# A change to a kernel

A Trainium2 kernel in raw Bass. Each change is traced through the code before it is run; then its result is given, and at the end why.

## The inputs

The reference program's inputs, by name, type and shape:

~~~text
x: float32 [10000, 512]
src: int32 [2500]
dst: int32 [2500]
edge_attr_8: float32 [2500, 8]
edge_weight: float32 [2500]
node_vec: float32 [10000]
L0_gnn_ln_g: float32 [512]
L0_gnn_ln_b: float32 [512]
L0_gnn_Wq: float32 [512, 512]
L0_gnn_bq: float32 [512]
L0_gnn_Wk: float32 [512, 512]
L0_gnn_bk: float32 [512]
L0_gnn_Wv: float32 [512, 512]
L0_gnn_bv: float32 [512]
L0_gnn_W1: float32 [512, 512]
L0_gnn_b1: float32 [512]
L0_gnn_W2: float32 [512, 512]
L0_gnn_b2: float32 [512]
L0_ffn_Wr: float32 [512, 4]
L0_ffn_br: float32 [4]
L0_ffn_Wgate: float32 [4, 512, 4]
L0_ffn_bgate: float32 [4, 4]
L0_ffn_W1: float32 [16, 512, 32]
L0_ffn_W3: float32 [16, 512, 32]
L0_ffn_W2: float32 [16, 32, 512]
L1_gnn_W0_1: float32 [512, 512]
L1_gnn_W1_1: float32 [512, 512]
L1_gnn_b1: float32 [512]
L1_gnn_W0_2: float32 [512, 512]
L1_gnn_W1_2: float32 [512, 512]
L1_gnn_b2: float32 [512]
L1_ffn_router_w: float32 [512, 8]
L1_ffn_w1: float32 [8, 512, 32]
L1_ffn_b1: float32 [8, 32]
L1_ffn_w2: float32 [8, 32, 512]
L1_ffn_b2: float32 [8, 512]
L1_ffn_gamma: float32 [8, 512]
L1_ffn_beta: float32 [8, 512]
~~~

## The kernel

This version passes the check below. Parts that the changes do not touch are left out, as marked.

~~~python
from contextlib import ExitStack
import concourse.bass as bass
from concourse import mybir
F32 = mybir.dt.float32
F32R = mybir.dt.float32r
BF16 = mybir.dt.bfloat16
I32 = mybir.dt.int32
ALU = mybir.AluOpType
ACT = mybir.ActivationFunctionType
X_AXIS = mybir.AxisListType.X
P = 128
D = 512
HALF_P = P // 2
KC = D // P
N = 10000
NG = 20
T = 4
GR = T * P
# ... lines 19 to 27 left out
HEADS = 8
HD = D // HEADS
# ... lines 30 to 32 left out
EXPERTS0 = 16
PER = P // EXPERTS0
XS = 4
SETS = 5
EXPERTS1 = 8
HID1 = 32
LOGITS = 2 * EXPERTS1
# ... lines 40 to 49 left out
def cols(g):
    return slice(0, LAST_COLS if g == NG - 1 else GR)
def hold(eng):
    eng.nop(nofuse=True)
class Steps:
    def __init__(self, eng, sem, base=0):
        self.eng, self.sem, self.base, self.n = eng, sem, base, 0
# ... lines 57 to 60 left out
    def settle(self):
        self.eng.wait_ge(self.sem, self.base + self.n)
    def link(self, ins):
        self(ins)
        self.settle()
class Core:
# ... lines 67 to 70 left out
    def sb(self, name, shape, dt=F32):
        return self.stack.enter_context(self.nc.sbuf_tensor(f"{self.tag}_{name}", shape, dt, side=self.side))
    def ps(self, name):
        return self.stack.enter_context(self.nc.psum_tensor(f"{self.tag}_{name}", [P, D], F32))
    def sem(self, name):
        self.sems.append(self.nc.alloc_semaphore(name=f"{self.tag}_{name}"))
        return self.sems[-1]
# ... lines 78 to 141 left out
QUAD = 32
class Softmax:
# ... lines 144 to 149 left out
        self.mixed = c.sb("mixed", [P, EP], F32R)
# ... lines 151 to 176 left out
    def part(self, v, g, n):
        s, low, up = self.steps, slice(0, P // 2), slice(P // 2, P)
        old, new, scale = self.expo[:, 0, :], self.expo[:, 1, :], self.level[:, 0:GR]
# ... lines 180 to 191 left out
    def high(self, act_, g):
        act_.wait_ge(self.chain, self.STEPS * (g + 1))
        act_.activation(self.mixed[:, g * GR:g * GR + GR], self.expo[:, 1, :], ACT.Copy).then_inc(self.high_made, 1)
    def low(self, v, g):
        v.wait_ge(self.high_made, g + 1)
        for q in (1, 3):
            rows, at = slice(q * QUAD, q * QUAD + QUAD), slice(g * GR, g * GR + GR)
# ... lines 199 to 203 left out
class Early:
# ... lines 205 to 219 left out
    def norm(self, act_, n):
        act_.wait_ge(self.shifted, 2 * n + 2)
        for t in range(T):
            act_.activation(self.x[n][:, t, :], self.x[n][:, t, :], ACT.Identity, bias=self.shift[n][:, t:t + 1],
                            scale=self.gain[n][:, t:t + 1]).then_inc(self.normed, 1)
# ... lines 225 to 248 left out
        k.rows = co.sb("rows", [P, T, D])
# ... lines 250 to 259 left out
def sort_sources(nc, a, k, r, hi, lo, bias, headsel, headsel2):
    with ExitStack() as stack:
# ... lines 262 to 290 left out
        def _(sp):
            sp.dma_start(col["s"][:], a["col_s"]).then_inc(keys_in["s"], 16)
            sp.dma_start(r.row["s"][:], a["key_s"].broadcast_to([P, EP])).then_inc(keys_in["s"], 16)
# ... lines 294 to 304 left out
            sp.dma_start(r.row["d"][:], a["key_d"].broadcast_to([P, EP])).then_inc(keys_in["d"], 16)
# ... lines 306 to 318 left out
        def _(pool):
            pool.iota(numbers[:], pattern=[[2, EP]], base=KEY_BASE + 1, channel_multiplier=0).then_inc(numbered, 1)
            pool.iota(own_numbers[:], pattern=[[2 * P, ET]], base=KEY_BASE, channel_multiplier=2).then_inc(numbered, 1)
# ... lines 322 to 325 left out
            pool.iota(empty_row[:], pattern=[[0, NT]], base=EP, channel_multiplier=1).then_inc(tails_made, 1)
# ... lines 327 to 350 left out
            s.link(pool.affine_select(out=k.ident[:], in_=k.ident[:], compare_op=ALU.not_equal, fill=1.0,
                                      base=0, pattern=[[-1, P]], channel_multiplier=1))
            s.link(pool.affine_select(out=headsel[:], in_=headsel[:], compare_op=ALU.is_ge, fill=0.0, base=0,
                                      pattern=[[P, KC], [-HD, HEADS]], channel_multiplier=1))
            s.link(pool.affine_select(out=headsel[:], in_=headsel[:], compare_op=ALU.is_ge, fill=0.0, base=HD - 1,
                                      pattern=[[-P, KC], [HD, HEADS]], channel_multiplier=-1))
            s.link(pool.affine_select(out=headsel2, in_=headsel2, compare_op=ALU.is_ge, fill=0.0, base=0,
                                      pattern=[[1, D]], channel_multiplier=-HD))
            s.link(pool.affine_select(out=headsel2, in_=headsel2, compare_op=ALU.is_ge, fill=0.0,
                                      base=HD - 1, pattern=[[-1, D]], channel_multiplier=HD))
# ... lines 361 to 364 left out
        def _(v):
# ... lines 366 to 382 left out
            for kc in range(KC):
                v.tensor_copy(b1_wide[:, kc, :], b1_col[:, kc:kc + 1].broadcast_to([P, P])).then_inc(wide_made, 1)
# ... lines 385 to 401 left out
        def _(act_):
# ... lines 403 to 407 left out
            for n in range(3):
                act_.wait_ge(stage_in[n], 16)
                for kc in range(KC):
                    act_.activation(hi[names[n]][:, kc, :], stage[n][:, kc, :], ACT.Copy,
                                    scale=ln_g[:, kc:kc + 1]).then_inc(hi_made, 1)
            act_.wait_ge(split_done, KC)
            act_.wait_ge(bias_done, 1)
            for ic in range(KC):
                act_.wait_ge(w12_done, ic + 1)
                act_.activation(w12[:, ic, :], pw[ic][:], ACT.Copy).then_inc(hi_made, 1)
# ... lines 418 to 438 left out
def project_edges(nc, a, k, stack, r, hi, lo, bias, headsel, headsel2, soft, spreads, value):
    c = Core(nc, stack, "qkv")
    same, rec = k.same, k.rec
    rows, rows_in = r.rows, r.rows_in
# ... lines 443 to 474 left out
        c.sem(n) for n in ("diagonal_made", "diagonal_summed", "flags_ready"))
    slots_out, slots_in = c.sem("slots_out"), c.sem("slots_in")
    repeats_made, repeated, spreads_made, attr_wide = (
        c.sem(n) for n in ("repeats_made", "repeated", "spreads_made", "attr_wide"))
# ... lines 479 to 542 left out
    def statistics0(v, g, x, ts):
        for t in ts:
            v.wait_ge(rows_in[x][t], 16 * g + 16)
            ins = v.bn_stats(st[x][:, t, :], rows[x][:, t, :])
        return ins
    def statistics(v, g, x, first=0):
        s = Steps(v, stats[x], NST * g)
        s.link(statistics0(v, g, x, range(first, T)))
        for t in range(T):
            ins = v.bn_aggr(mv[x][:, t, :], st[x][:, t, :])
# ... lines 553 to 571 left out
    def split_lo(v, g, x, t):
        v.wait_ge(hi_made[x], 4 * g + t + 1)
        v.tensor_tensor(xl[x][:, :, t * P:t * P + P], bank(g, x, t)[:].rearrange("p (c n) -> p c n", n=P),
                        xh[x][:, :, t * P:t * P + P].bitcast(F32), ALU.subtract).then_inc(lo_made[x], 1)
# ... lines 576 to 615 left out
        for cc in range(KC):
# ... lines 617 to 704 left out
    def norm(act_, g, x, t):
        if t == 0:
            act_.wait_ge(stats[x], NST * g + NST)
        act_.activation(rows[x][:, t, :], rows[x][:, t, :], ACT.Identity, bias=shift[x][:, t:t + 1],
                        scale=r2[x][:, t:t + 1]).then_inc(normed[x], 1)
    def split_hi(act_, g, x, t):
        act_.wait_ge(turned[x], 4 * g + t + 1 + 4)
        act_.activation(xh[x][:, :, t * P:t * P + P], bank(g, x, t)[:].rearrange("p (c n) -> p c n", n=P),
                        ACT.Copy).then_inc(hi_made[x], 1)
    @block.scalar
    def _(act_):
        def copy_flags(x, i):
            n = i + EG * "sd".index(x)
            act_.wait_ge(diagonal_summed, n + 1)
            act_.activation(same[x][:, i * GR + 1:(i + 1) * GR + 1], pk[n % 2][:], ACT.Copy).then_inc(flags_ready, 1)
# ... lines 720 to 722 left out
        def w12_split(cc):
            act_.wait_ge(w12_in, 16)
            act_.activation(hi["wq"][:, cc, :], w12[:, cc, :], ACT.Copy).then_inc(w12_high, 1)
# ... lines 726 to 732 left out
        for g in range(EG):
# ... lines 734 to 749 left out
            act_.activation(soft.score[:], p_attr[:], ACT.Copy).then_inc(attr_out, 1)
# ... lines 751 to 857 left out
def aggregate_values(nc, a, k, stack, hi, lo, early, soft, spreads, value):
# ... lines 859 to 867 left out
    spread, weighted, summed, hi_made, lo_made = (c.sem(n) for n in ("spread", "weighted", "summed", "hi_made", "lo_made"))
# ... lines 869 to 872 left out
    def _(v):
        def scan(g, cc):
            n = 4 * g + cc
            v.wait_ge(spread, n + 1)
# ... lines 877 to 881 left out
        def low(g, cc):
            v.wait_ge(hi_made, 4 * g + cc + 1)
            v.tensor_tensor(al[g % 2][:, cc, :], value[:, cc, g * GR + 1:g * GR + GR + 1], ah[g % 2][:, cc, :].bitcast(F32),
                            ALU.subtract).then_inc(lo_made, 1)
# ... lines 886 to 904 left out
        for cc in range(1, KC):
# ... lines 906 to 949 left out
    def _(act_):
        for g in range(EG):
            for cc in range(KC):
# ... lines 953 to 955 left out
                act_.activation(ah[g % 2][:, cc, :], value[:, cc, g * GR + 1:g * GR + GR + 1], ACT.Copy).then_inc(hi_made, 1)
            for n, source, high, _, _ in coming[g - 1:g] if g else ():
                act_.wait_ge(early.weight_in[n], 16)
                for part in range(KC):
                    act_.activation(high[:, part, :], source[:, part, :], ACT.Copy).then_inc(early.weight_high[n], 1)
# ... lines 961 to 983 left out
    def _(pe):
        def spread_weights(g, cc):
# ... lines 986 to 988 left out
            pe.matmul(new[n % 3][:], spreads[0][:, cc * P:cc * P + P], soft.mixed[:, at], start=True, stop=True)
            pe.matmul(old[n % 3][:], spreads[1][:, cc * P:cc * P + P], soft.mixed[:, at], start=True,
                      stop=True).then_inc(spread, 1)
# ... lines 992 to 1000 left out
        for cc in range(KC):
# ... lines 1002 to 1027 left out
def gather_sources(pool, k, stage, source, n):
    pool.indirect_dma_start(k.rows[:, n % T, :], None, source[:, :],
                            bass.IndirectOffsetOnAxis(ap=k.rec["d"][:, n, 0:1], axis=0),
                            bounds_check=NROWS - 1, oob_is_err=False).then_inc(k.rows_in[stage][n % T], 16)
def dense0_phase(nc, a, k, hi, lo, early, w11):
    with ExitStack() as stack:
        c = Core(nc, stack, "d0")
        w = {n: [hi[m], lo[m]] for n, m in (("w1", "wk"), ("w3", "wv"), ("w2", "wq"))}
# ... lines 1036 to 1041 left out
        act_out = c.sb("act_out", [P, 2, GR])
# ... lines 1043 to 1048 left out
        rs = [c.sb("rs0", [P, T]), early.rs1, c.sb("rs2", [P, T])]
        shift = [c.sb("shift0", [P, T]), early.shift1, c.sb("shift2", [P, T])]
# ... lines 1051 to 1073 stand in the diff
        means_made, squares_made = c.sem("means_made"), c.sem("squares_made")
        stats = [c.sem(f"stats{n}") for n in range(3)]
        shift_made = [c.sem(f"shift_made{n}") for n in range(2)]
        dev_made = c.sem("dev_made")
        pow_done = [c.sem(f"pow_done{n}") for n in range(3)]
# ... lines 1079 to 1085 stand in the diff
        route, exp_done, mix_turned, mix_out = (c.sem(n) for n in ("route", "exp_done", "mix_turned", "mix_out"))
        w11_stage = x[1][:].rearrange("p t n -> p (t n)").rearrange("p (c n) -> p c n", c=KC)
# ... lines 1088 to 1094 stand in the diff
            for c_ in range(NG):
                body(0, c_)
        def in_range(i, c_, ahead):
            return not isinstance(i, int) or 0 <= c_ + ahead < NG
        def tile_pairs(rows, b):
            return rows[:].rearrange("p (a b n) -> p a b n", a=2, b=2)[:, :, b, :]
# ... lines 1101 to 1103 left out
        def _(sp):
            sp.sem_inc(y_out[0], 16)
            sp.sem_inc(y_out[1], 16)
            sp.dma_start(rbias[:], a["e_br"].broadcast_to([P, SETS * 4])).then_inc(routed_in, 16)
# ... lines 1108 to 1114 stand in the diff
                for t in range(tiles(g)):
                    sp.wait_ge(y_made, 4 * g + t + 1)
                    sp.dma_start(k.y[ds(g * GR + t * P, P), :], y_place(g, t)).then_inc(y_out[t % 2], 16)
                if in_range(i, c_, XS - 1):
                    load(g + XS, (c_ - 1) % XS)
            sp.dma_start(w2_stage, chunks(a["e_w2"])).then_inc(w2_in, 16)
            load(2, 2)
            sp.wait_ge(w2_low, 1)
            load(3, 3)
            for c_ in range(NG):
                body(0, c_)
                if c_ == NG - 2:
                    sp.dma_start(w11_stage, chunks(a["g_w11"])).then_inc(w11_in, 16)
# ... lines 1128 to 1134 left out
        def _(pool):
            s = Steps(pool, consts)
            def order_constant():
# ... lines 1138 to 1152 stand in the diff
            def gather(g, t):
                pool.wait_ge(x1_made, 4 * g + t + 1)
                gather_values(pool, k, early, g, t)
            def body(i, c_):
                g = i * XS + c_
                if in_range(i, c_, 1) and g:
                    power(g + 1, 1)
                if in_range(i, c_, 2):
                    power(g + 2, 0)
                if in_range(i, c_, -1):
                    power(g - 1, 2)
                if in_range(i, c_, 3):
# ... lines 1165 to 1174 left out
            pool.sem_inc(pow_done[0], 2)
            pool.sem_inc(pow_done[1], 1)
# ... lines 1177 to 1183 stand in the diff
            pool.iota(own_place[:], pattern=[[P, ET]], base=0, channel_multiplier=1).then_inc(place_made, 1)
            pool.wait_ge(place_made, 1)
# ... lines 1186 to 1193 left out
        def statistics(v, g, u, n, first=0):
            s = Steps(v, stats[n], NSTAT * g)
            for t in range(first, tiles(g)):
                ins = v.bn_stats(st[n][:, t, :], x[u][:, t, :])
            s.link(ins)
            hold(v)
            for t in range(tiles(g)):
                ins = v.bn_aggr(mv[n][:, t, :], st[n][:, t, :])
            s.link(ins)
# ... lines 1203 to 1205 left out
        def _(v):
            v.sem_inc(hidden, 2)
            v.sem_inc(x2_made, 2)
            v.sem_inc(hl_made, 2)
# ... lines 1210 to 1218 stand in the diff
                if in_range(i, c_, -1):
                    v.wait_ge(x0_normed, 4 * g)
# ... lines 1221 to 1231 left out
            def front1_begin(i, c_, t):
                g = i * XS + c_
                if t == 0:
                    v.wait_ge(x1_made, 4 * g + tiles(g) + 4)
                    if in_range(i, c_, -1):
# ... lines 1237 to 1245 left out
            def low(g, n, t):
                bank = turn_bank[t] if g == 0 else ptr
                v.wait_ge(xh_made, 4 * g + t + 1)
                v.tensor_tensor(xl[n][:, :, t * P:t * P + P], bank[:].rearrange("p (c n) -> p c n", n=P),
                                xh[n][:, :, t * P:t * P + P].bitcast(F32), ALU.subtract).then_inc(xl_made, 1)
            def scale_up(g, cc):
                h = act_out[:, cc % 2, cols(g)]
                v.wait_ge(tanh_done, 4 * g + cc + 1)
                v.scalar_tensor_tensor(h, h, 1.0, pa[cc % 2][:, cols(g)], ALU.add, ALU.mult).then_inc(gated, 1)
# ... lines 1255 to 1257 left out
            def scale_gate(g, cc):
                h = act_out[:, cc % 2, cols(g)]
# ... lines 1260 to 1268 stand in the diff
                v.tensor_tensor(x[u][:, t, :], x[u][:, t, :], val[:, t, :], ALU.add).then_inc(x1_made, 1)
            def low_hidden(g, cc):
# ... lines 1271 to 1273 left out
                v.tensor_tensor(hl[:, cc, cols(g)], act_out[:, cc % 2, cols(g)], hh[:, cc, cols(g)].bitcast(F32),
                                ALU.subtract)\
# ... lines 1276 to 1282 left out
            def back_mean(i, c_):
                g = i * XS + c_
                v.wait_ge(x2_made, 4 * g + tiles(g) + 2)
                if in_range(i, c_, -1):
# ... lines 1287 to 1291 left out
            def back_variance(i, c_):
                g = i * XS + c_
                v.wait_ge(squares_made, 4 * g + tiles(g))
                if in_range(i, c_, -1):
# ... lines 1296 to 1302 left out
            def routing(g, between):
                s = Steps(v, route, NROUTE * g)
                def link(ins):
                    s.link(ins)
                    if s.n in between:
                        between[s.n]()
                        s.settle()
                v.wait_ge(logits_turned, g + 1)
                flat = prob[:].rearrange("p (t s) e -> p t (s e)", t=T)
                turned_ = ptr[:, 0:T * HALF_P].rearrange("p (t n) -> p t n", t=T)
                link(v.tensor_tensor(flat, turned_[:, :, 0:SET4], rbias[:].unsqueeze(1).broadcast_to([P, T, SET4]), ALU.add))
                link(v.tensor_tensor(flat, turned_[:, :, SET4:2 * SET4], flat, ALU.add))
                link(v.tensor_reduce(total[:], prob[:], X_AXIS, ALU.max))
                s(v.tensor_tensor(prob[:], prob[:], total[:].unsqueeze(2).broadcast_to([P, NS, 4]), ALU.subtract))
# ... lines 1317 to 1319 left out
                link(v.tensor_tensor(prob[:], prob[:], total[:].unsqueeze(2).broadcast_to([P, NS, 4]), ALU.mult))
                other = prob[:].unsqueeze(2).broadcast_to([P, NS, 4, 4])
                own = prob[:].unsqueeze(3).broadcast_to([P, NS, 4, 4])
                s(v.tensor_tensor(wins[:], other, own, ALU.is_gt))
                link(v.tensor_tensor(ties[:], other, own, ALU.is_equal))
                link(v.tensor_tensor(ties[:], ties[:], before[:].unsqueeze(1).broadcast_to([P, NS, 4, 4]), ALU.mult))
# ... lines 1326 to 1332 left out
                link(v.tensor_tensor(second[:], second[:], total[:].unsqueeze(2).broadcast_to([P, NS, 4]), ALU.mult))
                link(v.tensor_tensor(prob[:], one_hot[:], second[:], ALU.add))
                link(v.tensor_reduce(total[:], prob[:], X_AXIS, ALU.add))
                link(v.tensor_scalar(total[:], total[:], 1e-9, None, ALU.add))
# ... lines 1337 to 1350 stand in the diff
                    half = slice(2 * n, 2 * n + 2)
                    v.wait_ge(w11_high, 1)
                    v.tensor_tensor(w11[1][:, half, :], w11_stage[:, half, :], w11[0][:, half, :].bitcast(F32), ALU.subtract)\
# ... lines 1354 to 1385 left out
            def body(i, c_):
                g, u, u2, n1 = i * XS + c_, c_ % XS, (c_ + 2) % XS, (c_ + 1) % 2
                front, mid, behind = in_range(i, c_, 2), in_range(i, c_, 1), in_range(i, c_, -1)
                if behind:
                    back_mean(i, c_ - 1)
# ... lines 1391 to 1396 stand in the diff
                if mid:
                    low(g + 1, n1, 1)
# ... lines 1399 to 1403 left out
                if g == 0:
                    v.wait_ge(w2_high, 1)
                    v.tensor_tensor(w["w2"][1][:], w2_stage, w["w2"][0][:].bitcast(F32), ALU.subtract).then_inc(w2_low, 1)
                if behind:
                    back_variance(i, c_ - 1)
# ... lines 1409 to 1414 stand in the diff
                if front:
                    add(g + 2, u2, 0)
                    add(g + 2, u2, 1)
                scale_up(g, 2)
# ... lines 1419 to 1424 stand in the diff
                scale_up(g, 3)
                if front:
                    if tiles(g + 2) == T:
                        add(g + 2, u2, 3)
# ... lines 1429 to 1434 stand in the diff
                if mid:
                    def first_back():
# ... lines 1437 to 1447 left out
            v.sem_inc(stats[0], 2 * NSTAT)
            v.sem_inc(stats[1], NSTAT)
            v.sem_inc(shift_made[0], 4)
            v.sem_inc(shift_made[1], 1)
            constants()
            for t in range(T):
# ... lines 1454 to 1463 stand in the diff
            routing(0, {})
            front1(0, 1)
# ... lines 1466 to 1470 left out
        def _(act_):
            def norm0(g, u, t):
                if t == 0:
                    act_.wait_ge(shift_made[0], 2 * g + 2)
                act_.activation(x[u][:, t, :], x[u][:, t, :], ACT.Identity, bias=shift[0][:, t:t + 1],
                                scale=gain[:, t:t + 1]).then_inc(x0_normed, 1)
            def norm1(g, u):
                act_.wait_ge(shift_made[1], g + 1)
                for t in range(tiles(g)):
                    act_.wait_ge(turned, 4 * g + t + 1)
                    act_.activation(xf[:, t, :], x[u][:, t, :], ACT.Identity, bias=shift[1][:, t:t + 1],
                                    scale=rs[1][:, t:t + 1]).then_inc(x1_normed, 1)
                    if g == 0 and t:
                        high(0, 0, t - 1)
            def high(g, n, t):
                bank = turn_bank[t] if g == 0 else ptr
                act_.wait_ge(turned, 4 * g + t + 1 + 4)
                act_.activation(xh[n][:, :, t * P:t * P + P], bank[:].rearrange("p (c n) -> p c n", n=P), ACT.Copy)\
                    .then_inc(xh_made, 1)
            def tanh(g, cc):
                act_.wait_ge(up_done, 4 * g + cc + 1)
                act_.wait_ge(hl_made, 4 * g + cc + 1)
                act_.activation(act_out[:, cc % 2, cols(g)], pa[cc % 2][:, cols(g)], ACT.Tanh, scale=0.5).then_inc(tanh_done, 1)
            def split(g, cc):
                act_.wait_ge(hidden, 4 * g + cc + 1 + 2)
                if cc == 0:
                    act_.wait_ge(down_done, 4 * g + 4)
                act_.activation(hh[:, cc, cols(g)], act_out[:, cc % 2, cols(g)], ACT.Copy).then_inc(hh_made, 1)
            def logits_copy(g):
                act_.wait_ge(logits_done, g + 1)
                for b in range(2):
                    act_.activation(logit_t[pair_rows[b]].rearrange("p (a n) -> p a n", a=2), tile_pairs(ptr, b)[pair_rows[b]],
                                    ACT.Copy).then_inc(logits_out, 1)
            def softmax_exp(g):
                act_.wait_ge(route, NROUTE * g + 4)
# ... lines 1506 to 1514 stand in the diff
                if in_range(i, c_, -1):
                    act_.wait_ge(squares_made, 4 * g)
# ... lines 1517 to 1519 left out
            def finish(g, u, t):
# ... lines 1521 to 1523 left out
                act_.activation(y[:, t % 2, :], x[u][:, t, :], ACT.Identity, bias=shift[2][:, t:t + 1],
                                scale=rs[2][:, t:t + 1]).then_inc(y_made, 1)
            def body(i, c_):
                g, n1 = i * XS + c_, (c_ + 1) % 2
                u, u1, u2 = (c_ - 1) % XS, (c_ + 1) % XS, (c_ + 2) % XS
                front, mid, behind = in_range(i, c_, 2), in_range(i, c_, 1), in_range(i, c_, -1)
# ... lines 1530 to 1577 left out
            act_.activation(w["w2"][0][:], w2_stage, ACT.Copy).then_inc(w2_high, 1)
            bodies(act_, body)
            act_.wait_ge(w11_in, 16)
            act_.activation(w11[0][:], w11_stage, ACT.Copy).then_inc(w11_high, 1)
# ... lines 1582 to 1585 left out
            for t in range(LAST):
# ... lines 1587 to 1589 left out
                act_.activation(y_place(g, t), x[u][:, t, :], ACT.Identity, bias=shift[2][:, t:t + 1],
                                scale=rs[2][:, t:t + 1]).then_inc(y_made, 1)
        @block.tensor
        def _(pe):
# ... lines 1594 to 1607 stand in the diff
            def logits(g, n):
                pe.wait_ge(xl_made, 4 * g + tiles(g))
                for kc in range(KC):
                    pe.matmul(ptr[:, cols(g)], wr[:, kc, :], xh[n][:, kc, cols(g)], start=kc == 0, stop=False, skip_group_check=True)
                    last = pe.matmul(ptr[:, cols(g)], wr[:, kc, :], xl[n][:, kc, cols(g)], start=False, stop=kc == KC - 1,
                                     skip_group_check=True)
                last.then_inc(logits_done, 1)
            def turn_logits(g):
                pe.wait_ge(logits_out, 2 * g + 2)
                for a_ in range(2):
# ... lines 1618 to 1639 stand in the diff
                    pe.wait_ge(w2_low, 1)
                for cc in ccs:
# ... lines 1642 to 1648 left out
            def body(i, c_):
                g, n, n1 = i * XS + c_, c_ % 2, (c_ + 1) % 2
                mid = in_range(i, c_, 1)
                if g == 0:
                    for cc in range(2):
# ... lines 1654 to 1670 stand in the diff
                    if mid:
                        turn(g + 1, 1)
                    up(g, n, 1, "w3", pc, gate_done)
                if mid:
                    turn(g + 1, 2)
                up(g, n, 2, "w1", pa, up_done)
                if mid and tiles(g + 1) == T:
                    turn(g + 1, 3)
                up(g, n, 2, "w3", pc, gate_done)
                up(g, n, 3, "w1", pa, up_done)
                if mid:
                    logits(g + 1, n1)
                up(g, n, 3, "w3", pc, gate_done)
# ... lines 1684 to 1697 left out
class Beside:
# ... lines 1699 to 1702 left out
    def constants(self, pool):
        pass
# ... lines 1705 to 1712 left out
def messages(nc, k, stage, ahead, source, weight, jobs, table, beside, empty_rows=False):
    with ExitStack() as stack:
# ... lines 1715 to 1717 left out
        rows, rows_in = k.rows, k.rows_in[stage]
# ... lines 1719 to 1721 left out
        ptr = [c.ps(f"ptr{n}") for n in range(2)]
        po = [c.ps(f"po{n}") for n in range(2)]
# ... lines 1724 to 1730 left out
        def _(pool):
# ... lines 1732 to 1735 left out
            beside.constants(pool)
            if empty_rows:
# ... lines 1738 to 1741 left out
                for t in range(T):
                    pool.indirect_dma_start(rows[:, t, :], None, table[:, :],
                                            bass.IndirectOffsetOnAxis(ap=k.slot["d"][:, t:t + 1], axis=0),
                                            bounds_check=EP + P - 1, oob_is_err=False).then_inc(k.rows_in[3][t], 16)
        def copy_row(act_, g, t):
# ... lines 1747 to 1750 left out
            act_.activation(out[:, t % 2, :], po[t % 2][:], ACT.Copy).then_inc(row_out, 1)
        @block.scalar
        def _(act_):
            act_.sem_inc(row_out, 2)
            act_.sem_inc(scaled, 4)
            def scale(g, t):
# ... lines 1757 to 1759 left out
            def high(g, t):
                act_.wait_ge(summed, 4 * g + t + 1 + 4)
                act_.wait_ge(done, 4 * g + t + 1)
                act_.activation(sh[:, t % 2, :], sums[:, t, :], ACT.Copy).then_inc(hi_made, 1)
# ... lines 1764 to 1777 left out
            def split_high(n):
                act_.wait_ge(loaded[n], 16 * KC)
                act_.activation(jobs[n][2][:], jobs[n][1][:], ACT.Copy).then_inc(weight_high, 1)
# ... lines 1781 to 1867 left out
def conv_phase(nc, a, k, prep, w11):
    with ExitStack() as stack:
# ... lines 1870 to 1874 left out
        consts, w12_in, w12_high, w12_low = (c.sem(n) for n in ("consts", "w12_in", "w12_high", "w12_low"))
        y_in = [c.sem(f"y_in{t}") for t in range(T)]
        def spread_loads(sp, n):
            prep.loads(sp, n)
            if n == 13:
                sp.dma_start(diag[:], a["diag"]).then_inc(consts, 16)
                for n in range(2):
                    sp.dma_start(bias[n][:], a[f"g_b{n + 1}"].broadcast_to([P, D])).then_inc(consts, 16)
# ... lines 1883 to 1886 left out
        beside.prefetch, beside.late_loads, beside.zeros, beside.constants = spread_loads, load_rows, prep.zeros, prep.constants
# ... lines 1888 to 1977 left out
        def _(v):
            v.sem_inc(summed, 4)
            v.sem_inc(own_made, 2)
            v.wait_ge(consts, 48)
# ... lines 1982 to 2047 left out
        def _(act_):
            def high(g, t, bank, hi, made, ready):
                act_.wait_ge(ready, 4 * g + t + 1)
                act_.activation(hi[:, t % 2, :], bank[t % 2][:], ACT.Copy).then_inc(made, 1)
            def high_y(g, t):
                act_.wait_ge(y_turned, 4 * g + t + 1 + 4)
                act_.activation(yh[:, t % 2, :], pty[t % 2][:], ACT.Copy).then_inc(yh_made, 1)
# ... lines 2055 to 2063 left out
            act_.activation(yh[:, 0, :], pty[0][:], ACT.Copy).then_inc(yh_made, 1)
# ... lines 2065 to 2070 left out
            for n in range(2):
                act_.activation(w11[0][:, 2 * n:2 * n + 2, :], w12_stage[n], ACT.Copy).then_inc(w12_high, 1)
# ... lines 2073 to 2144 left out
def expert_weights(nc, a, k, c, ci, x):
    x.w1, x.w2t = ([c.sb(f"{n}_{h}", [P, KC, FC1 * P], F32R) for h in ("hi", "lo")] for n in ("w1", "w2t"))
# ... lines 2147 to 2153 left out
    x.spread = c.sb("spread", [P, FC1 * P], F32R)
    x.earlier = c.sb("earlier", [P, EXPERTS1, EXPERTS1])
    w1 = ci.sb("w1", [P, KC, FC1 * P])
# ... lines 2157 to 2169 left out
    arrived, chain, consts, turned, gram_done, square_done, zeroed = (
        ci.sem(n) for n in ("arrived", "chain", "consts", "turned", "gram_done", "square_done", "zeroed"))
# ... lines 2172 to 2174 left out
    def loads(sp, n):
        E1 = EXPERTS1
        if n == 8:
            sp.dma_start(w1[:], chunks(a["f_w1"])).then_inc(arrived, 16)
# ... lines 2179 to 2184 left out
        elif n < E1:
            e = n
            at = slice((e % per) * HID1, (e % per + 1) * HID1)
            for t, n in ((b2r, "f_b2"), (gr, "f_gamma")):
                sp.dma_start(t[at, e // per, :], a[n][e:e + 1, :].broadcast_to([HID1, D])).then_inc(arrived, 16)
# ... lines 2190 to 2200 left out
    def constants(pool):
        s = Steps(pool, consts)
        for t, value in ((is_lo, 1.0), (blocks, 1.0), (sp1, 1.0), (sp2, 1.0), (x.earlier, -2.0 ** -120)):
            s(pool.memset(t[:], value))
        s.settle()
        def band(m, base, pattern, mult, width):
            s.link(pool.affine_select(out=m, in_=m, compare_op=ALU.is_ge, fill=0.0, base=base,
                                      pattern=pattern, channel_multiplier=mult))
            s.link(pool.affine_select(out=m, in_=m, compare_op=ALU.is_ge, fill=0.0, base=width - 1 - base,
                                      pattern=[[-q, n] for q, n in pattern], channel_multiplier=-mult))
        band(is_lo[:], -TERMS, [[0, 1]], 1, TERMS)
        band(blocks[:], 0, [[-HID1, per], [0, HID1]], 1, HID1)
        band(sp1[:], 0, [[1, FC1 * P]], -HID1, HID1)
        band(sp2[:], 2 * TERMS * HID1, [[1, FC1 * P]], -HID1, HID1)
        s(pool.affine_select(out=x.earlier[:], in_=x.earlier[:], compare_op=ALU.is_gt, fill=0.0, base=0,
                             pattern=[[1, EXPERTS1], [-1, EXPERTS1]], channel_multiplier=0))
# ... lines 2217 to 2231 left out
    def arithmetic(v, n):
        if n == 0:
            s.eng = v
            v.wait_ge(consts, 14)
# ... lines 2236 to 2323 left out
    programs.loads, programs.zeros, programs.constants = loads, zeros, constants
# ... lines 2325 to 2328 left out
def message2_phase(nc, a, k, keep, prep, w12):
# ... lines 2330 to 2339 left out
    def scales(act_, t):
        act_.wait_ge(first_gains, 1)
        act_.wait_ge(k.y_in[0][t], 16)
        act_.activation(k.x3[0][:, t, :], k.x3[0][:, t, :], ACT.Copy, scale=first_gain[:, t:t + 1]).then_inc(first_scaled, 1)
# ... lines 2344 to 2358 left out
        messages(nc, k, 2, T, k.h, w12, [], k.message2, beside, empty_rows=True)
def dense1_phase(nc, a, k, ex, out):
    with ExitStack() as stack:
# ... lines 2362 to 2373 left out
        base = [c.sb(f"base{n}", [P, T, LOGITS]) for n in range(2)]
# ... lines 2375 to 2387 left out
        parts = c.sb("parts", [P, T, P], F32R)
        coef_t = c.sb("coef_t", [P, GR], F32R)
        pu, pq = ([c.ps(f"{n}{i}") for i in range(2)] for n in ("pu", "pq"))
        ptr, psm, pb, px = (c.ps(n) for n in ("ptr", "psm", "pb", "px"))
        pox, po1 = [pu[0], pb, pq[0], pb], [pu[1], px, pq[1], px]
        NSHIFT, NCOEF, NVAR, NROUTE, EXP_STEP = 5, 8, 4, 10, 2
        consts, first_means = c.sem("consts"), c.sem("first_means")
# ... lines 2395 to 2405 left out
        up_done, hid_made, hh_made, hl_made = (c.sem(n) for n in ("up_done", "hid_made", "hh_made", "hl_made"))
# ... lines 2407 to 2417 left out
        def in_range(i, c_, ahead):
            return not isinstance(i, int) or 0 <= c_ + ahead < NG
# ... lines 2420 to 2487 left out
        def _(act_):
# ... lines 2489 to 2500 left out
            def scale_y(i, c_, t):
# ... lines 2502 to 2505 left out
                act_.activation(x3[u][:, t, :], x3[u][:, t, :], ACT.Copy, scale=gain[:, t:t + 1]).then_inc(affine, 1)
# ... lines 2507 to 2517 left out
            def norm(i, c_, t):
# ... lines 2519 to 2525 left out
                act_.activation(xf[:, t, :], x3[u][:, t, :], ACT.Identity, bias=pair[u][:, t, 1:2],
                                scale=pair[u][:, t, 0:1]).then_inc(normed, 1)
# ... lines 2528 to 2531 left out
            def hidden(g, n, fc):
                act_.wait_ge(up_done, FC1 * g + fc + 1)
                act_.activation(hid[n][:, fc, cols(g)], pu[fc][:, cols(g)], ACT.Relu, bias=ex.b1[:, fc:fc + 1]).then_inc(hid_made, 1)
            def hidden_high(g, n, fc):
                act_.wait_ge(hid_made, FC1 * g + fc + 1)
                act_.activation(hh[:, fc, cols(g)], hid[n][:, fc, cols(g)], ACT.Copy).then_inc(hh_made, 1)
            def weighted_high(g, fc):
                act_.wait_ge(scaled, FC1 * g + fc + 1)
                act_.activation(ch[:, fc, cols(g)], weighted[:, fc, cols(g)], ACT.Copy).then_inc(ch_made, 1)
# ... lines 2541 to 2546 left out
            def softmax_exp(g):
                act_.wait_ge(route, NROUTE * g + EXP_STEP)
                act_.activation(prob[:], prob[:], ACT.Exp).then_inc(exp_done, 1)
            def body(i, c_):
# ... lines 2551 to 2574 left out
                if behind:
                    act_.wait_ge(coef_turned, g)
                    act_.activation(coef_t[:], px[:], ACT.Copy).then_inc(coef_out, 1)
# ... lines 2578 to 2627 left out
        def _(v):
            v.sem_inc(mul_done, 16)
            v.memset(parts[:, :, 3 * TERMS:P].bitcast(F32), 0.0).then_inc(consts, 1)
            v.memset(terms[:, :, TERMS - 1:TERMS], 1.0).then_inc(consts, 1)
            for n in range(2):
                v.memset(base[n][:, :, 0:EXPERTS1], 0.0).then_inc(consts, 1)
                v.memset(place[:, n, :], float(n)).then_inc(consts, 1)
# ... lines 2635 to 2746 left out
            def scale(g, n, fc):
# ... lines 2748 to 2855 left out
        def _(pe):
# ... lines 2857 to 2909 left out
            def spread(g, fc):
                if fc:
                    pe.wait_ge(scaled, FC1 * g + fc)
                else:
                    pe.wait_ge(coef_out, g + 1)
                pe.matmul(pb[:], ex.spread[:, fc * P:fc * P + P], coef_t[:], start=True, stop=True)\
                  .then_inc(spread_done, 1)
# ... lines 2917 to 2983 left out
    def dram(name, shape, dt=F32):
# ... lines 2985 to 2994 left out
        k.ident, k.ones = c.sb("ident", [P, P]), c.sb("ones", [P, P])
# ... lines 2996 to 3070 left out
~~~

## The check

Each version is built for the chip and then run in the instruction-level simulator with its race detector on. The run must end, and the outputs must be finite and agree with the reference within bounds. A version can fail by a data race, a semaphore race, a deadlock, NaN or inf, wrong values, a read of memory that it has not written, or a refusal by the build. The simulator fills memory that was never written with NaN and refuses most reads of bytes that still belong to an earlier tile.

## Change 1, to the kernel above

~~~diff
--- before.py
+++ after.py
@@ -1051,23 +1051,21 @@
         gain = c.sb("gain", [P, T])
         rbias = c.sb("rbias", [P, SETS * 4])
         before = c.sb("before", [P, 4, 4])
-        expert = c.sb("expert", [P, P])
-        expert2 = c.sb("expert2", [P, P])
-        expert_r = c.sb("expert_r", [P, P], F32R)
         NS = T * SETS
         prob, one_hot, second, rank = (c.sb(n, [P, NS, 4]) for n in ("prob", "one_hot", "second", "rank"))
         total = c.sb("total", [P, NS])
         wins, ties = (c.sb(n, [P, NS, 4, 4]) for n in ("wins", "ties"))
-        mix = c.sb("mix", [P, T, EXPERTS0])
-        parts = c.sb("parts", [P, T, HALF_P], F32R)
-        mix_t = c.sb("mix_t", [P, GR], F32R)
+        mix = c.sb("mix", [P, T, QUAD])
+        mix_rows = c.sb("mix_rows", [EXPERTS0, GR])
+        mix_wide = c.sb("mix_wide", [P, GR])
         pa, pc, po = ([c.ps(f"{n}{i}") for i in range(2)] for n in ("pa", "pc", "po"))
-        ptr, pmix = c.ps("ptr"), c.ps("pmix")
+        ptr = c.ps("ptr")
         turn_bank = [ptr, pa[0], pa[1], pc[0]]
         w2_stage = x[XS - 1][:].rearrange("p t n -> p (t n)").rearrange("p (c n) -> p c n", c=KC)
         own_place = c.sb("own_place", [P, ET], I32)
         place_made, slots_out, slots_in = c.sem("place_made"), c.sem("slots_out"), c.sem("slots_in")
-        consts, router_made, expert_made, routed_in = (c.sem(n) for n in ("consts", "router_made", "expert_made", "routed_in"))
+        consts, router_made, routed_in = (c.sem(n) for n in ("consts", "router_made", "routed_in"))
+        mix_in = c.sem("mix_in")
         w2_in, w2_high, w2_low = early.weight_in[2], early.weight_high[2], early.weight_low[2]
         x_in = early.x_in + [c.sem(f"x_in{n}") for n in range(2, XS)]
         y_out = [c.sem(f"y_out{n}") for n in range(2)]
@@ -1079,7 +1077,7 @@
         x0_normed = early.normed
         x1_made, x1_normed, x2_made, y_made = (c.sem(n) for n in ("x1_made", "x1_normed", "x2_made", "y_made"))
         turned, xh_made, xl_made = (c.sem(n) for n in ("turned", "xh_made", "xl_made"))
-        up_done, gate_done, mixed, tanh_done = (c.sem(n) for n in ("up_done", "gate_done", "mixed", "tanh_done"))
+        up_done, gate_done, tanh_done = (c.sem(n) for n in ("up_done", "gate_done", "tanh_done"))
         gated, hidden, hh_made, hl_made = (c.sem(n) for n in ("gated", "hidden", "hh_made", "hl_made"))
         down_done, logits_done, logits_out, logits_turned = (
             c.sem(n) for n in ("down_done", "logits_done", "logits_out", "logits_turned"))
@@ -1088,7 +1086,7 @@
         w11_in, w11_high, w11_low = (c.sem(n) for n in ("w11_in", "w11_high", "w11_low"))
         first_rows = 2
         block = stack.enter_context(nc.Block(no_gpsimd_drain=True))
-        NSTAT, NROUTE = 4, 26
+        NSTAT, NROUTE = 4, 24
         SET4 = SETS * 4
         pair_rows = [slice(0, HALF_P), slice(HALF_P, P)]
         def bodies(eng, body):
@@ -1108,7 +1106,14 @@
             def load(g, u):
                 sp.dma_start(x[u][:], a["x"][ds(g * GR, GR), :].rearrange("(t p) n -> p t n", p=P))\
                   .then_inc(x_in[u], 16)
+            def widen_mix(g):
+                sp.wait_ge(hidden, KC * g + 2)
+                sp.wait_ge(mix_out, T * g + T)
+                rows = mix_rows[:, cols(g)]
+                sp.dma_start(mix_wide[:, cols(g)], rows.unsqueeze(1).broadcast_to([EXPERTS0, PER, rows.shape[1]]))                  .then_inc(mix_in, 16)
             def body(i, c_):
+                if in_range(i, c_, 0):
+                    widen_mix(i * XS + c_)
                 if not in_range(i, c_, -1):
                     return
                 g = i * XS + c_ - 1
@@ -1138,15 +1143,6 @@
                 s.link(pool.memset(before[:], 1.0))
                 s(pool.affine_select(out=before[:], in_=before[:], compare_op=ALU.is_gt, fill=0.0, base=0,
                                      pattern=[[1, 4], [-1, 4]], channel_multiplier=0))
-            def constants():
-                s(pool.memset(expert[:], 0.25))
-                s(pool.memset(expert2[:], 0.25))
-                s.settle()
-                for m, off in ((expert, 0), (expert2, P)):
-                    s.link(pool.affine_select(out=m[:], in_=m[:], compare_op=ALU.is_ge, fill=0.0, base=off,
-                                              pattern=[[1, P]], channel_multiplier=-PER))
-                    s.link(pool.affine_select(out=m[:], in_=m[:], compare_op=ALU.is_ge, fill=0.0,
-                                              base=PER - 1 - off, pattern=[[-1, P]], channel_multiplier=PER))
             def power(g, n):
                 pool.wait_ge(stats[n], NSTAT * g + 4 if n < 2 else 2 * g + 1)
                 pool.tensor_tensor(rs[n][:], ve[n][:], k.half_neg[:, 0:T], ALU.pow).then_inc(pow_done[n], 1)
@@ -1177,7 +1173,6 @@
             order_constant()
             for t in range(T):
                 gather(1, t)
-            constants()
             power(1, 1)
             for t in range(T):
                 gather(2, t)
@@ -1210,9 +1205,8 @@
             def constants():
                 for b in range(2):
                     v.memset(wr[:, :, b * HALF_P + 2 * SET4:(b + 1) * HALF_P].bitcast(F32), 0.0).then_inc(router_made, 1)
-                    v.memset(tile_pairs(mix_t, 1 - b)[pair_rows[b]].bitcast(F32), 0.0).then_inc(router_made, 1)
                 v.tensor_copy(wr[:, :, HALF_P:HALF_P + 2 * SET4], wr[:, :, 0:2 * SET4].bitcast(F32)).then_inc(router_made, 1)
-                v.memset(parts[:, :, 2 * EXPERTS0:HALF_P].bitcast(F32), 0.0).then_inc(router_made, 1)
+                v.memset(mix[:, :, EXPERTS0:QUAD], 0.0).then_inc(router_made, 1)
             def front0_begin(i, c_):
                 g = i * XS + c_
                 v.wait_ge(x_in[c_ % XS], i * 16 + 16 * (c_ // XS + 1))
@@ -1260,9 +1254,11 @@
                 v.wait_ge(gated, 8 * g + 2 * cc + 1)
                 v.wait_ge(gate_done, 4 * g + cc + 1)
                 v.tensor_tensor(h, h, pc[cc % 2][:, cols(g)], ALU.mult).then_inc(gated, 1)
+            def scale_mix(g, cc):
+                h = act_out[:, cc % 2, cols(g)]
                 v.wait_ge(gated, 8 * g + 2 * cc + 2)
-                v.wait_ge(mixed, g + 1)
-                v.tensor_tensor(h, h, pmix[:, cols(g)], ALU.mult).then_inc(hidden, 1)
+                v.wait_ge(mix_in, 16 * g + 16)
+                v.tensor_tensor(h, h, mix_wide[:, cols(g)], ALU.mult).then_inc(hidden, 1)
             def add(g, u, t):
                 v.wait_ge(x0_normed, 4 * g + t + 1)
                 v.wait_ge(val_in[t], 16 * g + 16)
@@ -1337,14 +1333,11 @@
                 link(v.reciprocal(total[:], total[:]))
                 link(v.tensor_tensor(prob[:], prob[:], total[:].unsqueeze(2).broadcast_to([P, NS, 4]), ALU.mult))
                 sets = prob[:].rearrange("p (t s) e -> p t s e", t=T)
+                v.wait_ge(mix_turned, g + 1)
                 for t in range(T):
-                    ins = v.tensor_tensor(mix[:, t, :].rearrange("p (s e) -> p s e", e=4), sets[:, t, 1:SETS, :],
+                    ins = v.tensor_tensor(mix[:, t, 0:EXPERTS0].rearrange("p (s e) -> p s e", e=4), sets[:, t, 1:SETS, :],
                                           sets[:, t, 0, :].unsqueeze(2).broadcast_to([P, 4, 4]), ALU.mult)
-                link(ins)
-                v.wait_ge(mix_turned, g + 1)
-                link(v.tensor_copy(parts[:, :, 0:EXPERTS0], mix[:]))
-                s(v.tensor_tensor(parts[:, :, EXPERTS0:2 * EXPERTS0], mix[:], parts[:, :, 0:EXPERTS0].bitcast(F32),
-                                  ALU.subtract))
+                s(ins)
                 assert s.n == NROUTE
             def tail(g, u):
                 def w11_split(n):
@@ -1391,6 +1384,7 @@
                 chunk(g, 0)
                 if mid:
                     low(g + 1, n1, 0)
+                scale_mix(g, 0)
                 low_hidden(g, 0)
                 if front:
                     front0_begin(i, c_ + 2)
@@ -1409,6 +1403,7 @@
                 if front:
                     front0_end(g + 2)
                 scale_gate(g, 1)
+                scale_mix(g, 1)
                 low_hidden(g, 1)
                 if behind:
                     back_end(g - 1)
@@ -1419,6 +1414,7 @@
                 if mid and tiles(g + 1) == T:
                     low(g + 1, n1, 3)
                 scale_gate(g, 2)
+                scale_mix(g, 2)
                 if front:
                     add(g + 2, u2, 2)
                 low_hidden(g, 2)
@@ -1429,6 +1425,7 @@
                     front1_begin(i, c_ + 2, 0)
                     front1_begin(i, c_ + 2, 1)
                 scale_gate(g, 3)
+                scale_mix(g, 3)
                 if front and tiles(g + 2) == T:
                     front1_begin(i, c_ + 2, 2)
                 low_hidden(g, 3)
@@ -1454,10 +1451,7 @@
                 low(0, 0, t)
             for t in range(T):
                 add(1, 1, t)
-            v.wait_ge(consts, 8)
-            v.tensor_tensor(expert_r[:], expert[:], expert2[:], ALU.add).then_inc(expert_made, 1)
-            v.wait_ge(expert_made, 1)
-            v.tensor_copy(expert_r[HALF_P:HALF_P + 2 * EXPERTS0], expert_r[0:2 * EXPERTS0].bitcast(F32)).then_inc(expert_made, 1)
+            v.wait_ge(consts, 2)
             for t in range(T - 1):
                 front1_begin(0, 1, t)
             v.wait_ge(routed_in, 16)
@@ -1506,9 +1500,11 @@
                 act_.activation(prob[:], prob[:], ACT.Exp).then_inc(exp_done, 1)
             def mix_copy(g):
                 act_.wait_ge(mix_turned, g + 2)
-                for b in range(2):
-                    act_.activation(tile_pairs(mix_t, b)[pair_rows[b]], ptr[pair_rows[b], 0:2 * P].rearrange("p (a n) -> p a n", a=2),
-                                    ACT.Copy).then_inc(mix_out, 1)
+                if g:
+                    act_.wait_ge(hidden, KC * g + 2)
+                for t in range(T):
+                    act_.activation(mix_rows[:, t * P:t * P + P], ptr[t * QUAD:t * QUAD + EXPERTS0, 0:P], ACT.Copy, scale=0.25)\
+                        .then_inc(mix_out, 1)
             def squares(i, c_, ts=range(T)):
                 g, u = i * XS + c_, c_ % XS
                 act_.wait_ge(means_made, 2 * g + 1)
@@ -1594,14 +1590,14 @@
             pe.sem_inc(turned, 4)
             pe.sem_inc(down_done, 4)
             pe.sem_inc(mix_turned, 1)
-            pe.wait_ge(router_made, 6)
+            pe.wait_ge(router_made, 4)
             def turn(g, t, first=False):
                 pe.wait_ge(x1_normed, 4 * g + t + 1)
                 bank = turn_bank[t] if first else ptr
                 if t and not first:
                     pe.wait_ge(xl_made, 4 * g + t)
                 elif not first:
-                    pe.wait_ge(mix_out, 2 * g)
+                    pe.wait_ge(mix_out, T * g)
                 for kc in range(KC):
                     last = pe.transpose(bank[:, kc * P:kc * P + P], xf[:, t, kc * P:kc * P + P], k.ident[:])
                 last.then_inc(turned, 1)
@@ -1618,22 +1614,16 @@
                     last = pe.transpose(ptr[:, a_ * P:a_ * P + P], logit_t[:, a_ * P:a_ * P + P], k.ident[:])
                 last.then_inc(logits_turned, 1)
             def up(g, n, cc, name, out, done):
-                if name == "w1":
-                    pe.wait_ge(hidden, 4 * g + cc + 1)
+                if name == "w1" and g + cc > 1:
+                    pe.wait_ge(gated, 8 * g + 2 * cc - 2)
                 sl = slice(cc * P, cc * P + P)
                 for kc in range(KC):
                     last = split3(pe, out[cc % 2][:, cols(g)], (w[name][0][:, kc, sl], w[name][1][:, kc, sl]),
                                   (xh[n][:, kc, cols(g)], xl[n][:, kc, cols(g)]), kc == 0, kc == KC - 1)
                 last.then_inc(done, 1)
-            def spread(g):
-                pe.wait_ge(hidden, KC * g + 2)
-                pe.matmul(pmix[:, cols(g)], expert_r[:], mix_t[:, cols(g)], start=True, stop=True).then_inc(mixed, 1)
             def turn_mix(g):
                 pe.wait_ge(route, NROUTE * g + NROUTE)
-                for a_ in range(2):
-                    last = pe.transpose(ptr[:, a_ * P:a_ * P + P],
-                                        parts[:, 2 * a_:2 * a_ + 2, :].rearrange("p t n -> p (t n)").bitcast(F32), k.ident[:])
-                last.then_inc(mix_turned, 1)
+                pe.transpose(ptr[:, 0:P], mix[:].rearrange("p t n -> p (t n)"), k.ident[:]).then_inc(mix_turned, 1)
             def down(g, t, ccs):
                 sl = slice(t * P, t * P + P)
                 if g == 0 and t == 0:
@@ -1654,17 +1644,12 @@
                         up(0, 0, cc, "w1", pa, up_done)
                         up(0, 0, cc, "w3", pc, gate_done)
                     turn_mix(0)
-                    pe.wait_ge(expert_made, 2)
-                    pe.wait_ge(mix_out, 2)
-                    spread(0)
                     turn(1, 0)
                     turn(1, 1)
                 else:
                     up(g, n, 0, "w1", pa, up_done)
                     turn_mix(g)
                     up(g, n, 0, "w3", pc, gate_done)
-                    pe.wait_ge(mix_out, 2 * g + 2)
-                    spread(g)
                     if mid:
                         turn(g + 1, 0)
                     up(g, n, 1, "w1", pa, up_done)
~~~

### Trace

1. The diff, hunk by hunk.
 - Allocations: `expert`, `expert2`, `expert_r`, `parts`, `mix_t` and bank `pmix` go. `mix` becomes [P, 4, 32], and `mix_rows` [16, 512], `mix_wide` [P, 512] and semaphore `mix_in` are new. `expert_made` and `mixed` go.
 - `NROUTE` goes from 26 to 24.
 - SP: `widen_mix(g)` opens each `body`.
 - Pool: `constants()` and its call go.
 - DVE `constants`: a memset of `mix`'s padding replaces those of `mix_t` and `parts`.
 - DVE: the second multiply of `scale_gate` moves to `scale_mix`, which waits on `mix_in`. `routing` writes `mix` directly. Four `scale_mix` calls enter the body, and the start-up drops `expert_r`.
 - ACT: `mix_copy` makes four copies from `ptr` with scale 0.25.
 - PE: `router_made` 4, `turn` waits `T * g`, `up` waits on `gated`, `spread` goes, `turn_mix` is one transpose.

2. Space and counts. Bytes per partition removed: 3*512 + 1024 + 2048 + 256 (old `mix`) = 4864. Added: 512 + 2048 + 2048 = 4608. SBUF does not grow, and PSUM loses one bank. `router_made` now gets 2 (loop) + 1 (copy) + 1 (memset) = 4, as waited. `NROUTE` loses the copy and the subtract: 26 - 2 = 24. Pool `consts` loses the eight-step block from `constants`, and `order_constant` leaves its two steps, matching `wait_ge(consts, 2)`.

3. `turn_mix`: `mix` flattens to 4*32 = 128 columns. The transpose puts tile t, expert e on partition 32t + e of `ptr[:, 0:P]`. The memset covers columns 16 to 31 and `routing` covers 0 to 15, so all bytes are written before the PE reads them. `mix` is rewritten for g after `v.wait_ge(mix_turned, g + 1)`; the initial 1 plus g transposes covers the read of g-1. Closed.

4. `mix_copy` reads `ptr[t * QUAD:t * QUAD + EXPERTS0, 0:P]`, starting at partitions 0, 32, 64 and 96. ScalarE may read PSUM by the Trainium skill's PSUM page, and the output lies in SBUF at partition 0. `mix_out` rises by 4 a group, so `turn(g+1, 0)` waits 4(g+1): group g's copies are done before `ptr` is rewritten. Closed.

5. Does `up` lose a guard? `gated` rises by 2 a chunk. Chunk n = 4g + cc reuses the banks of chunk n-2, needing 2(n-1) = 8g + 2cc - 2, as written. `if name == "w1" and g + cc > 1` also skips g = 1, cc = 0, which would need 6. Those banks were last read by `scale_up(0, 2)` and `scale_gate(0, 2)`. The downs' calls lie in lines left out. None stands in the printed part of the PE body, and DVE body 1 opens with `back_mean(0)`, waiting for `x2_made` of group 0. The downs of group 0 therefore precede the PE's `up(1, ..., 2, ...)`, whose wait on `gated` needs DVE past that point. They must stand at the end of PE body 0, and they consume `hl` of chunk 3, made after all the `gated` increments of group 0. The skipped wait is covered.

6. Reuse of the new buffers. `widen_mix(g)` waits `hidden >= 4g + 2`: initial 2 plus all 4g chunks, so every read of `mix_wide` for g-1 is over. `mix_copy(g)` for g > 0 waits for the same value; the `hidden` increments follow DVE's wait on `mix_in` 16g, so the DMA's read of `mix_rows` is over too. Closed.

7. The DMA's operands: the source is 16 partitions, then a zero-step dim of 8, then the columns; the destination is 128 partitions. Both hold equal element counts in the order 8e + j. The source's later dim steps 0, not whole partitions, and the Trainium skill's DMA page allows a source to repeat. Whether the builder accepts the differing shapes is not shown.

8. Can SP reach `widen_mix(0)` when it is needed? SP's lines before the loop are `sp.dma_start(w2_stage, ...)`, `load(2, 2)`, `sp.wait_ge(w2_low, 1)`, `load(3, 3)`, then `body(0, c_)`. The first `body` has c_ = 0, `in_range(0, 0, 0)` holds, and `widen_mix(0)` is issued. The increment to 16 of `mix_in` thus lies behind `w2_low >= 1` on SP's own queue.

9. Who raises `w2_low`? DVE's body for g = 0: `v.tensor_tensor(w["w2"][1][:], w2_stage, ...).then_inc(w2_low, 1)`, under `if g == 0`. The name is `early.weight_low[2]`, but SP first loads `w2_stage` in this phase, ACT makes `w2_high` here, and `load(3, 3)` overwrites the same `x[3]`. The split shown is therefore the producer.

10. DVE's order for g = 0: `chunk(0, 0)`, `low(1, n1, 0)`, `scale_mix(0, 0)`, `low_hidden(0, 0)`, `front0_begin`, later `low(1, n1, 1)`, and only after that the `if g == 0` block. `scale_mix(0, 0)` executes `v.wait_ge(mix_in, 16 * g + 16)`, that is 16. The architecture page of the Trainium skill gives each engine one instruction stream with its own program counter, so DVE does not step past this wait.

11. Values at that point: `mix_in` = 0, raised only by `widen_mix`. SP sits at `w2_low >= 1` with the value 0. DVE sits at `mix_in >= 16`. ACT can still finish `mix_copy(0)`, bringing `mix_out` to 4, but that frees neither. The old code had no such edge: `scale_gate(0, 0)` waited on `mixed`, which PE raised from ACT's copies without SP.

12. Does a later trip matter? For g = 1, SP's `widen_mix(1)` precedes the stores of y for group 0, which need `back_end(0)` after `scale_mix(1, 1)`. That order is consistent. Only the start-up closes the cycle.

13. Weighing: every schedule meets the cycle SP (`w2_low`) to DVE (`mix_in`) to SP in the first group. A refusal over the DMA's shapes is only possible. The forecast is a hang in dense0 at g = 0.

Verdict before the run: it deadlocks (chance of passing: 3 in 100).

### Result

The version deadlocked.

~~~text
DeadlockException: Deadlock detected!
simulate(): machine quiescent with 39 timeline(s) still parked — deadlock:
  core 0 I-3880: parked on SemWait { wait: SyncWait { sync_type: semaphore, id: 213, ant_name: Some("early_weight_low2"), wait_mode: sem_ge_imm, wait_value: Some(1), wait_reg: None }, receive_overhead_ns: 0 }
  core 0 I-4166: parked on SemWait { wait: SyncWait { sync_type: semaphore, id: 130, ant_name: Some("d0_stats0"), wait_mode: sem_ge_imm, wait_value: Some(12), wait_reg: None }, receive_overhead_ns: 35 }
  core 0 I-4731: parked on SemWait { wait: SyncWait { sync_type: semaphore, id: 123, ant_name: Some("d0_mix_in"), wait_mode: sem_ge_imm, wait_value: Some(16), wait_reg: None }, receive_overhead_ns: 7 }
  core 0 I-8074: parked on SemWait { wait: SyncWait { sync_type: semaphore, id: 154, ant_name: Some("d0_hidden"), wait_mode: sem_ge_imm, wait_value: Some(3), wait_reg: None }, receive_overhead_ns: 4 }
  core 0 I-9537: parked on SemWait { wait: SyncWait { sync_type: semaphore, id: 149, ant_name: Some("d0_xl_made"), wait_mode: sem_ge_imm, wait_value: Some(6), wait_reg: None }, receive_overhead_ns: 29 }
[cut]
~~~

## Trying a fix

Steps 8 to 11 found this fault. I-3880, on `early_weight_low2` at 1, is SP's `sp.wait_ge(w2_low, 1)`; I-4731, on `d0_mix_in` at 16, is DVE's `scale_mix(0, 0)`. The message is cut after five waits. Only group 0's `widen_mix` must precede SP's wait.

~~~diff
--- before.py
+++ after.py
@@ -1113,8 +1113,8 @@
                 sp.dma_start(mix_wide[:, cols(g)], rows.unsqueeze(1).broadcast_to([EXPERTS0, PER, rows.shape[1]]))                  .then_inc(mix_in, 16)
             def body(i, c_):
+                if not in_range(i, c_, -1):
+                    return
                 if in_range(i, c_, 0):
                     widen_mix(i * XS + c_)
-                if not in_range(i, c_, -1):
-                    return
                 g = i * XS + c_ - 1
                 for t in range(tiles(g)):
@@ -1125,4 +1125,5 @@
             sp.dma_start(w2_stage, chunks(a["e_w2"])).then_inc(w2_in, 16)
             load(2, 2)
+            widen_mix(0)
             sp.wait_ge(w2_low, 1)
             load(3, 3)
~~~

`widen_mix(0)` needs `hidden` 2, DVE's initial increment, and `mix_out` 4. PE parked at `xl_made` 6, inside `turn(1, 2)`, so it had passed `turn(1, 0)` and `mix_out` was 4. DVE can then reach `w2_low`. The moved early return skips c_ = 0, so `mix_in` still rises by 16 a group; no space changes. The remaining risk is a hidden second fault: ACT's order in later groups is left out, and the values are unchecked. Chance of passing: 83 in 100.

The patched version passed the check.

The run confirms that the patched version completes and its values agree; it was not run on a chip. The patch cures the fault and keeps the whole change. It gives up no overlap: `load(3, 3)` waits for `w2_low`, which DVE already raises only after `scale_mix(0, 0)`. The forecast's "DVE can then reach `w2_low`" rested partly on left-out lines; the pass bears it out. The two hunks were not tested separately.

## Why change 1 failed

The deciding rule comes from the code, with one in-order stream per engine: a wait must not stand ahead of the instruction on which its own raiser depends. Before the change PE raised `mixed` from ACT's copies, so no wait on SP stood between them and DVE. The waits of SP and DVE form a cycle that no timing opens, so a chip would hang too (not run).

The trace in hindsight. The forecast was right, by the real cause. Steps 8 to 11 decided it.

One step is false. Step 2 says Pool "loses the eight-step block"; it has two memsets and four `affine_select` links, six steps. The old wait of 8 was those six plus the two of `order_constant`, so 2 stays right.

Step 5 rested on left-out lines for the downs. For `pa[0]` the printed lines are enough: `logits(1, n1)` waits `xl_made` for 8, and DVE's `low(1, n1, 3)` comes after `scale_up(0, 2)`. Step 7's doubt is settled: the kernel built with those DMA shapes, and the patched version ran them. Step 11's `mix_out` of 4 is confirmed by where PE was parked. Step 12's consistency in later groups fits the pass.

To carry over. When work moves to another engine's stream, list every wait standing ahead of each of its issues there, start-up lines included, and check that none of them is raised, directly or through another engine, only after a wait for that work.
